# A change to a kernel

A Trainium2 kernel in raw Bass. Each change is traced through the code before it is run; then its result is given, and at the end why.

## The inputs

The reference program's inputs, by name, type and shape:

~~~text
L0_attn_x: float32 [1, 1024, 256]
L0_attn_Wq: float32 [16, 256, 16]
L0_attn_bq: float32 [16, 16]
L0_attn_Wk: float32 [16, 256, 16]
L0_attn_bk: float32 [16, 16]
L0_attn_Wv: float32 [16, 256, 16]
L0_attn_bv: float32 [16, 16]
L0_attn_Wo: float32 [256, 256]
L0_attn_bo: float32 [256]
L0_ffn_router_w: float32 [32, 256]
L0_ffn_router_b: float32 [32]
L0_ffn_gate_w: float32 [32, 192, 256]
L0_ffn_up_w: float32 [32, 192, 256]
L0_ffn_down_w: float32 [32, 256, 192]
L0_ffn_shared_gate_w: float32 [192, 256]
L0_ffn_shared_up_w: float32 [192, 256]
L0_ffn_shared_down_w: float32 [256, 192]
L1_attn_wq: float32 [256, 256]
L1_attn_wk: float32 [256, 256]
L1_attn_wv: float32 [256, 256]
L1_attn_wo: float32 [256, 256]
L1_ffn_w_norm: float32 [256]
L1_ffn_w_router: float32 [256, 32]
L1_ffn_w_gate: float32 [32, 256, 176]
L1_ffn_w_up: float32 [32, 256, 176]
L1_ffn_w_down: float32 [32, 176, 256]
L1_ffn_sw_gate: float32 [256, 704]
L1_ffn_sw_up: float32 [256, 704]
L1_ffn_sw_down: float32 [704, 256]
L1_ffn_w_shared_gate: float32 [256, 1]
~~~

## The kernel

This version passes the check below. Parts that the changes do not touch are left out, as marked.

~~~python
import numpy as np
import concourse.bass as bass
from concourse import mybir
from contextlib import ExitStack
F32 = mybir.dt.float32
BF16 = mybir.dt.bfloat16
I32 = mybir.dt.int32
U32 = mybir.dt.uint32
ALU = mybir.AluOpType
ACT = mybir.ActivationFunctionType
AX = mybir.AxisListType
P = 128
T = 1024
NT = T // P
D = 256
KD = D // P
H = 16
DH = D // H
HG = 4
NG = H // HG
CH = 512
NC = T // CH
TPC = CH // P
E = 32
K = 4
SCALE = DH ** -0.5
LN_EPS = 1e-5
RMS_EPS = 1e-6
BIG = 1.0e30
SKIP = float(1 << 20)
CAP = 128
PARTS = 3
Q_PARTS = ((0, 3, 0), (3, 3, 1), (6, 1, 2))
K_PARTS = ((0, 3), (3, 3), (6, 1))
NPROD = 7
KQ = NPROD * DH
NSH = 2
KX = KQ + NSH
ONES_AT = KQ // 32 * 32
INTER = (192, 176)
SHARED = (192, 704)
HALF = P // 2
FULL = 1
SFULL = tuple(w // P for w in SHARED)
UPC = 2 * FULL + 1
EW = KD * UPC * P + D
TILES = (64, 32)
E0 = (0, TILES[0])
R0 = (0, TILES[0] // 4)
NR = (E, E + 1)
SLOT_TILES = ((0, 2), (2, NT))
RING = 4
SLOTS_AT = D
GATES_AT = D + K
TOKEN_AT = D + 2 * K
W = TOKEN_AT + 1
def exp_steps():
    return [(c, b) for c in range(NC) for b in range(TPC * (c + 1))]
STEPS = exp_steps()
NSTEP = len(STEPS)
def max_units():
    units = []
    for i in range(NT):
        if i >= TPC:
            units += [(0, i, hh, 1, 0, CH) for hh in range(HG)]
        w = (i % TPC + 1) * P
        n = {1: 4, 2: 2, 3: 1, 4: 1}[w // P]
        units += [(1, i, hh, n, (i // TPC) * CH, w) for hh in range(0, HG, n)]
    return units
MAX_UNITS = max_units()
NMAX = len(MAX_UNITS)
CHUNK_UNITS = [sum(u[1] < TPC * (c + 1) for u in MAX_UNITS) for c in range(NC)]
RB = 3
PB = 3
def schedule():
    out = [("max", 0, u) for u in range(CHUNK_UNITS[0])] + [("rows", 0, 0)]
    rest = [("max", 0, u) for u in range(CHUNK_UNITS[0], NMAX)] + [("rows", 0, 1)]
    last = NG * NSTEP
    for st in range(last + 2):
        g, s = divmod(st, NSTEP)
        if s == 0 and g + 1 < NG:
            nxt = [("max", g + 1, u) for u in range(NMAX)]
        more = []
        if g == 0 and s < TPC:
            more = rest[:5]
            rest = rest[5:]
            if s == TPC - 1:
                more += rest
        elif g + 1 < NG:
            more = nxt[:6 if g == 0 else 4]
            nxt = nxt[len(more):]
        if g + 1 < NG:
            for c in range(NC):
                if s == ((6, NSTEP - 2)[c] if g else NSTEP - 2):
                    more.append(("rows", g + 1, c))
        if s == TPC + 3 and g < NG:
            more.append(("turn", NC * g))
        if s == 3 and 0 < g < NG:
            more.append(("turn", NC * g - 1))
        for p in range(2):
            if st < last:
                out.append(("score", st, p))
            out += more[:1]
            more = more[1:]
        if st >= 2:
            out.append(("weigh", st - 2))
        out += more
    return out + [("turn", NC * NG - 1)]
SCHEDULE = schedule()
UNITS = [x for x in SCHEDULE if x[0] in ("max", "rows", "turn")]
UNIT_NO = {x: n for n, x in enumerate(UNITS)}
EMPTIED = [sum(y[0] != "rows" for y in UNITS[:n + 1]) for n in range(len(UNITS))]
ROWS_DONE = [sum(y[0] == "rows" for y in UNITS[:n + 1]) for n in range(len(UNITS))]
DIAGONAL = [b >= TPC * c for c, b in STEPS]
def masked_steps(st):
    g, s = divmod(st, NSTEP)
    return g * sum(DIAGONAL) + sum(DIAGONAL[:s + 1])
NORMS = (("attention0a", TPC), ("attention0b", TPC), ("output0", NT), ("experts0", TPC), ("sum0", NT),
         ("attention1", TPC), ("output1", NT), ("experts1", NT), ("sum1", NT))
SCALED = {name: n + 1 for n, (name, _) in enumerate(NORMS)}
NORMED = {name: sum(t for _, t in NORMS[:n]) for n, (name, _) in enumerate(NORMS)}
DVE_PARTS = ((0, 0), (0, 1))
POOL_PARTS = ((1, 0), (1, 1))
TURNS = tuple(f"{x}{L}" for L in range(2) for x in ("a", "y", "f"))
def turned(tag):
    return KD * TURNS.index(tag)
class Chain:
    def __init__(self, eng, sem):
        self.eng, self.sem, self.n = eng, sem, 0
    def step(self, ins):
        self.n += 1
        ins.then_inc(self.sem, 1)
    def wait(self, back=0):
        self.eng.wait_ge(self.sem, self.n - back)
    def link(self, ins):
        self.step(ins)
        self.wait()
def build(nc, a, out):
    ctx = ExitStack()
    with ctx:
        sems = {}
        def S(name):
            if name not in sems:
                sems[name] = ctx.enter_context(nc.semaphore(name))
            return sems[name]
        def left(L, m, j, part):
            who, those = ("pool", POOL_PARTS) if (m, j) in POOL_PARTS else ("dve", DVE_PARTS)
            return S(f"left{part}_{who}"), len(those) * L + those.index((m, j)) + 1
        def max_rows(eng, L, g, c):
            for j in range(NSH):
                eng.dma_start(QA[KQ + j:KQ + j + 1, HG * g:HG * (g + 1), c * CH:(c + 1) * CH],
                              mT[HG * j:HG * (j + 1), c * CH:(c + 1) * CH]).then_inc(S(f"max_rows{L}_{c}"), 16)
        def take_part(eng, L, m, j, part):
            eng.wait_ge(S(f"parts_p{part}_{L}"), 2 * m + j + 1)
            q = qkf[:, j, m, :]
            eng.tensor_tensor(q if part == 1 else parts[:, j, m, 2, :], q, parts[:, j, m, part - 1, :], ALU.subtract)\
               .then_inc(left(L, m, j, part)[0], 1)
        def sb(name, shape, dt=F32):
            return ctx.enter_context(nc.sbuf_tensor(name, shape, dt))
        qk_parts = [nc.dram_tensor(f"qk_parts{L}", (2, PARTS, DH, H, T), BF16).ap() for L in range(2)]
        slot_rows = [nc.dram_tensor(f"slot_rows{L}", (TILES[L] * P, W), F32).ap() for L in range(2)]
        acc = [[nc.dram_tensor(f"acc{L}_{x}", (T + P, D), F32).ap() for x in range(2)] for L in range(2)]
        xres = sb("xres", [P, NT, D])
        xn = sb("xn", [P, NT, W])
# ... lines 165 to 169 left out
        before = sb("before", [P, P], BF16)
# ... lines 171 to 183 left out
        bias_v = sb("bias_v", [P, D])
        bias_o = sb("bias_o", [P, D])
        cos_t = sb("cos_t", [P, T])
        sin_t = sb("sin_t", [P, T])
        V = sb("V", [P, NT, H, 32])
        w_sgu = sb("w_sgu", [P, KD, 2 * SHARED[1]])
        w_sdn = sb("w_sdn", [P, SFULL[1] + 1, D])
        w_rt = sb("w_rt", [P, KD, E + 1])
        b_rt = sb("b_rt", [P, E])
        w_nm = sb("w_nm", [P, D])
        QA = sb("QA", [P, H, T], BF16)
        KA = sb("KA", [P, H, T], BF16)
        X = sb("X", [P, 10240])
# ... lines 197 to 208 left out
        KAf = KA[:, :, :].rearrange("p h t -> p (h t)").bitcast(F32)
        rows = X[:, 0:RING * W].rearrange("p (r n) -> p r n", r=RING)
        rowsT = X[:, 1088:1600].rearrange("p (r k n) -> p r k n", r=2, k=KD)
        eact = X[:, 1600:2112].rearrange("p (r n) -> p r n", r=2)
# ... lines 213 to 220 left out
        w_rest = KAf[:, RING * EW:RING * (EW + D)].rearrange("p (r n) -> p r n", r=RING)
        empty = sb("empty", [P, W])
        own_first = sb("own_first", [P, RING])
        pause = sb("pause", [P, RING])
# ... lines 225 to 228 left out
        iota_e = sb("iota_e", [P, E])
        iota_t = sb("iota_t", [1, TILES[0]])
        upto = sb("upto", [E, 2, E], BF16)
        upto_n = sb("upto_n", [E, 2 * E], BF16)
# ... lines 233 to 246 left out
        tend = sb("tend", [1, E])
        dest = sb("dest", [P, NT, E])
        slot = sb("slot", [P, NT, K])
        slot_i = sb("slot_i", [P, NT * K], I32)
        texp = X[0:1, 0:TILES[0]]
        texp_i = sb("texp_i", [1, TILES[0]], I32)
        tmap = X[0:1, 1024:1024 + TILES[0] * E]
        ps = ctx.enter_context(nc.psum_tensor("ps", [P, 8, CH], F32))
        block = ctx.enter_context(nc.Block())
        @block.sync
        def _(sp):
            xt = a["x"].rearrange("(t p) d -> p t d", p=P)
            for n in range(NC):
                sp.dma_start(xres[:, n * TPC:(n + 1) * TPC, :], xt[:, n * TPC:(n + 1) * TPC, :])\
                  .then_inc(S(f"x_in{n}"), 16)
            def attention_weights(L):
                sp.dma_start(w_qkv[:, :, :, :], a[f"qkv{L}"].rearrange("a (k p) n -> p a k n", p=P))\
                  .then_inc(S(f"w_qkv{L}"), 16)
            def output_weights(L):
                sp.dma_start(w_o[:, :, :], a[f"wo{L}"].rearrange("(k p) n -> p k n", p=P)).then_inc(S(f"w_o{L}"), 16)
            def row_of(dst, name, sem):
                n = dst.shape[1]
                sp.dma_start(dst[:, :], a[name].rearrange("(o n) -> o n", o=1).broadcast_to([P, n])).then_inc(sem, 16)
            def expert_constants(L):
                n, f = (2 * SFULL[L] + 1) * P, SFULL[L]
                sp.dma_start(w_rt[:, :, 0:NR[L]], a[f"router{L}"].rearrange("(k p) n -> p k n", p=P))\
                  .then_inc(S(f"w_router{L}"), 16)
                sp.dma_start(w_sgu[:, :, 0:n], a[f"sgu{L}"]).then_inc(S(f"w_shared{L}"), 16)
                sp.dma_start(w_sdn[:, 0:f, :], a[f"sdn{L}"][0:f * P, :].rearrange("(c p) n -> p c n", p=P))\
                  .then_inc(S(f"w_shared{L}"), 16)
                sp.dma_start(w_sdn[0:SHARED[L] - f * P, f, :], a[f"sdn{L}"][f * P:SHARED[L], :])\
                  .then_inc(S(f"w_shared{L}"), 16)
            def empty_slots(L, i):
                sp.dma_start(slot_rows[L][i * P:(i + 8) * P, :].rearrange("(t p) d -> p t d", p=P),
                             empty[:, :].rearrange("p (o d) -> p o d", o=1).broadcast_to([P, 8, W]))\
                  .then_inc(S(f"slots_empty{L}"), 16)
            def zero_sums(L):
                sp.dma_start(acc[L][0][T:T + P, :], empty[:, 0:D]).then_inc(S(f"acc_start{L}"), 16)
                sp.dma_start(acc[L][1].rearrange("(t p) d -> p t d", p=P),
                             empty[:, 0:D].rearrange("p (o d) -> p o d", o=1).broadcast_to([P, NT + 1, D]))\
                  .then_inc(S(f"acc_start{L}"), 16)
            attention_weights(0)
            sp.dma_start(bias_qk[:, :, :], a["bqk"]).then_inc(S("bias_qkv"), 16)
            row_of(bias_v, "bv", S("bias_qkv"))
            for L in range(2):
                if L == 1:
                    sp.wait_ge(S("attn_proj0"), NT)
                    attention_weights(1)
                for m in range(KD):
                    for part in range(PARTS):
                        for j in range(2):
                            if part < 2:
                                sp.wait_ge(S(f"parts_p{part + 1}_{L}"), 2 * m + j + 1)
                            else:
                                sp.wait_ge(*left(L, m, j, 2))
                            sp.dma_start(qk_parts[L][j, part, :, 8 * m:8 * (m + 1), :].rearrange("d h t -> h d t"),
                                         parts[:, j, m, part, :]).then_inc(S(f"parts_out{L}"), 16)
                    sp.wait_ge(S(f"parts_out{L}"), 16 * 2 * PARTS * (m + 1))
                    if m == 0:
                        sp.wait_ge(S(f"k_ones{L}"), 1)
                    for g in range(2 * m, 2 * m + 2):
                        hs = slice(HG * g, HG * (g + 1))
                        for r, n, part in Q_PARTS:
                            src = qk_parts[L][0, part:part + 1, :, hs, :].rearrange("o d h t -> o d (h t)")
                            sp.dma_start(QA[DH * r:DH * (r + n), hs, :].rearrange("p h t -> p (h t)"),
                                         src.broadcast_to([n, DH, HG * T])).then_inc(S(f"qa_rows{L}_{g}"), 16)
                        for r, n in K_PARTS:
                            src = qk_parts[L][1, 0:n, :, hs, :].rearrange("r d h t -> (r d) (h t)")
                            sp.dma_start(KA[DH * r:DH * (r + n), hs, :].rearrange("p h t -> p (h t)"), src)\
                              .then_inc(S(f"qa_rows{L}_{g}"), 16)
                if L == 0:
                    row_of(bias_o, "bo", S("bias_o"))
                    row_of(b_rt, "router_b", S("bias_o"))
                    row_of(w_nm, "w_norm", S("bias_o"))
                    sp.dma_start(cos_t[:, :], a["cos"]).then_inc(S("rope"), 16)
                    sp.dma_start(sin_t[:, :], a["sin"]).then_inc(S("rope"), 16)
                    expert_constants(0)
                    sp.wait_ge(S("empty"), 1)
                output_weights(L)
                for g in range(NG):
                    for c in range(NC if g else 0):
                        sp.wait_ge(S(f"maxT{L}"), NC * g + c + 1)
                        max_rows(sp, L, g, c)
                    if L == 0:
                        for i in range(16 * g, 16 * g + 16, 8):
                            empty_slots(0, i)
                        empty_slots(1, 8 * g)
                if L == 0:
                    zero_sums(0)
                    zero_sums(1)
                rest = INTER[L] - P
                def weights_in(r, e):
                    sp.dma_start(w_ex[:, r, :], a[f"ex{L}"][bass.ds(e, 1)].rearrange("o p n -> (o p) n"))\
                      .then_inc(S(f"w_ex_{r}"), 16)
                    sp.dma_start(w_rest[0:rest, r, :], a[f"dn{L}"][bass.ds(e, 1)].rearrange("o p n -> (o p) n"))\
                      .then_inc(S(f"w_rest_{r}"), 16)
                def experts_of(i):
                    if L == 1:
                        return [i + r for r in range(RING)]
                    return [sp.value_load(texp_i[0:1, bass.ds(i + r, 1)], min_val=0, max_val=E - 1)
                            for r in range(RING)]
                sp.wait_ge(S(f"attn_proj{L}"), NT)
                if L == 0:
                    sp.wait_ge(S("tile_expert"), 1)
                for r, e in enumerate(experts_of(0)):
                    weights_in(r, e)
                sp.wait_ge(S(f"sh_sb{L}"), NT)
                sp.dma_start(acc[L][0][0:T, :].rearrange("(t p) d -> p t d", p=P), shout).then_inc(S(f"acc_start{L}"), 16)
                with sp.Fori(RING, TILES[L] - RING + 1, RING) as i0:
                    for r, e in enumerate(experts_of(i0)):
                        sp.wait_ge(S("e_down"), E0[L] + i0 + (r - RING + 1))
                        weights_in(r, e)
                for x in range(2):
                    sp.wait_ge(S(f"added_{x}"), 16 * (E0[L] + TILES[L]) // 2)
                for n in range(NC):
                    for x, dst in enumerate((shout, sum_odd)):
                        sp.dma_start(dst[:, n * TPC:(n + 1) * TPC, :],
                                     acc[L][x][n * CH:(n + 1) * CH, :].rearrange("(t p) d -> p t d", p=P))\
                          .then_inc(S(f"sums_in{L}_{n}"), 16)
                if L == 0:
                    expert_constants(1)
            for n in range(NC):
                sp.wait_ge(S("final"), TPC * (n + 1))
                sp.dma_start(out.rearrange("(t p) d -> p t d", p=P)[:, n * TPC:(n + 1) * TPC, :],
                             xres[:, n * TPC:(n + 1) * TPC, :]).then_inc(S("out"), 16)
            sp.wait_ge(S("out"), 16 * NC)
        @block.gpsimd
        def _(pool):
            ch = Chain(pool, S("pool_own"))
            ch.step(pool.memset(empty[:, 0:TOKEN_AT], 0.0))
            ch.step(pool.iota(empty[:, TOKEN_AT:W].bitcast(I32), pattern=[[0, 1]], base=T, channel_multiplier=1))
            for i in range(NT):
                ch.step(pool.iota(xn[:, i, TOKEN_AT:W].bitcast(I32), pattern=[[0, 1]], base=i * P, channel_multiplier=1))
            ch.step(pool.iota(own_first[:, :], pattern=[[P, RING]], base=0, channel_multiplier=1,
                              allow_small_or_imprecise_dtypes=True))
            for t in (identf, identb, mask_q):
                ch.step(pool.memset(t[:, :], 0.0))
            for t in (before, ones, ones_row):
                ch.step(pool.memset(t[:, :], 1.0))
            ch.step(pool.memset(upto[:, :, :], 1.0))
            ch.step(pool.iota(iota_e[:, :], pattern=[[1, E]], base=0, channel_multiplier=0,
                              allow_small_or_imprecise_dtypes=True))
            ch.step(pool.iota(iota_t[:, :], pattern=[[1, TILES[0]]], base=0, channel_multiplier=0,
                              allow_small_or_imprecise_dtypes=True))
            ch.step(pool.iota(lev[:, :], pattern=[[P, NT]], base=0, channel_multiplier=0,
                              allow_small_or_imprecise_dtypes=True))
            ch.wait()
            pool.memset(empty[:, 0:1], 0.0).then_inc(S("empty"), 1)
            for t in (identf, identb):
                ch.step(pool.affine_select(out=t[:, :], in_=t[:, :], compare_op=ALU.not_equal, fill=1.0,
                                           base=0, pattern=[[-1, P]], channel_multiplier=1))
            ch.step(pool.affine_select(out=mask_q[:, :], in_=mask_q[:, :], compare_op=ALU.is_ge, fill=-BIG,
                                       base=0, pattern=[[-1, P]], channel_multiplier=1))
            ch.step(pool.affine_select(out=before[:, :], in_=before[:, :], compare_op=ALU.is_ge, fill=0.0,
                                       base=-1, pattern=[[1, P]], channel_multiplier=-1))
            for x in range(2):
                ch.step(pool.affine_select(out=upto[:, x, :], in_=upto[:, x, :], compare_op=ALU.is_ge, fill=0.0,
                                           base=x - 1, pattern=[[1, E]], channel_multiplier=-1))
            ch.wait()
            pool.memset(empty[:, 0:1], 0.0).then_inc(S("consts"), 1)
            pool.wait_ge(S("consts"), 1)
            for L in range(2):
                if L == 1:
                    pool.wait_ge(S("e_down"), TILES[0])
                    pool.wait_ge(S("e_seen"), TILES[0])
                pool.memset(KA[ONES_AT:KX, :, :], 1.0).then_inc(S(f"k_ones{L}"), 1)
                pool.wait_ge(S(f"k_ones{L}"), 1)
                for m in range(KD):
                    if L == 1:
                        if m == 0:
                            pool.wait_ge(S("rope"), 32)
                        for j in range(2):
                            n = 2 * m + j
                            pool.wait_ge(S(f"qk_sb{L}"), (n + 1) * NC)
                            if m == 1:
                                pool.wait_ge(S("roped"), n - 1)
                            pool.tensor_tensor(by_cos[:, j, :], qkf[:, j, m, :], cos_t[:, :], ALU.mult)\
                                .then_inc(S("by_cos"), 1)
                    for part in (1, 2):
# ... lines 426 to 431 left out
                pool.memset(V[:, :, :, DH:DH + 1], 1.0).then_inc(S(f"v_pad{L}"), 1)
                for st in range(NG * NSTEP):
                    c, b = STEPS[st % NSTEP]
                    if not DIAGONAL[st % NSTEP]:
                        continue
                    off = b * P - c * CH
                    block_p = probs[:, st % PB, :, off:off + P]
                    pool.wait_ge(S(f"exp{L}"), 2 * st + 2)
                    pool.affine_select(out=block_p, in_=block_p, compare_op=ALU.is_ge, fill=0.0, base=0,
                                       pattern=[[0, HG], [1, P]], channel_multiplier=-1).then_inc(S(f"masked{L}"), 1)
                pool.wait_ge(S(f"slots_empty{L}"), 16 * TILES[L] // 8)
                for i in range(NT):
                    for c, (t0, _) in enumerate(SLOT_TILES):
                        if i == t0:
                            pool.wait_ge(S(f"slot_no{L}"), 2 * (c + 1))
                    for k in range(K):
                        n = i * K + k
                        pool.indirect_dma_start(
                            out=slot_rows[L], out_offset=bass.IndirectOffsetOnAxis(ap=slot_i[:, n:n + 1], axis=0),
                            in_=xn[:, i, :], in_offset=None, bounds_check=TILES[L] * P - 1, oob_is_err=False)\
                            .then_inc(S(f"scattered{L}"), 16)
                def add_rows(blk, r):
                    i = blk * RING + r
                    pool.wait_ge(S("e_sb"), E0[L] + i + 1)
                    pool.tensor_tensor(pause[:, r:r + 1], empty[:, 0:1], empty[:, 1:2], ALU.add).then_inc(S("e_seen"), 1)
                    pool.wait_ge(S(f"acc_start{L}"), 16 * 3)
                    pool.indirect_dma_start(
                        out=acc[L][r % 2], out_offset=bass.IndirectOffsetOnAxis(ap=token[:, r:r + 1], axis=0),
                        in_=erows[:, r % 2, :], in_offset=None,
                        compute_op=ALU.add).then_inc(S(f"added_{r % 2}"), 16)
                for r in range(RING):
                    add_rows(0, r)
                with pool.Fori(1, TILES[L] // RING) as blk:
                    for r in range(RING):
                        add_rows(blk, r)
        @block.tensor
        def _(pe):
            pe.wait_ge(S("consts"), 1)
            def turn_out(tag, n):
                return S("xT_act" if n == 0 else "xT_dve"), turned(tag) + KD
            def transposes(tag, src, ready):
                for n in range(NC):
                    pe.wait_ge(*ready[n])
                    for k in range(KD):
                        for i in range(TPC):
                            mm = pe.transpose(ps[:, KD * n + k, i * P:(i + 1) * P],
                                              src[:, TPC * n + i, k * P:(k + 1) * P], identf[:, :])
                        mm.then_inc(S("turned"), 1)
            for L in range(2):
# ... lines 481 to 499 left out
                for i in range(NT):
                    pe.wait_ge(S(f"qk_sb{L}"), 5 + i // 2)
                    dst = ps[:, 4 + i // 2, i % 2 * D:(i % 2 + 1) * D]
                    for k in range(KD):
                        mm = pe.matmul(dst, xT[:, k, i * P:(i + 1) * P], w_qkv[:, 2, k, :],
                                       start=(k == 0), stop=(k == KD - 1 and L == 1))
                    if L == 0:
                        mm = pe.matmul(dst, ones_row[:, :], bias_v[0:1, :], start=False, stop=True)
                    mm.then_inc(S(f"v_ps{L}"), 1)
                def unit(x):
                    n = UNIT_NO[x]
                    bank = n % RB
                    if n >= RB:
                        if UNITS[n - RB][0] == "rows":
                            pe.wait_ge(S(f"maxT{L}"), ROWS_DONE[n - RB])
                        else:
                            pe.wait_ge(S(f"unit_out{L}"), EMPTIED[n - RB])
                    if x[0] == "max":
                        _, g, u = x
                        _, i, h0, nh, s0, w = MAX_UNITS[u]
                        for j in range(nh):
# ... lines 521 to 524 left out
                            if diag:
                                mm = pe.matmul(ps[:, bank, (j + 1) * w - P:(j + 1) * w], identb[:, :], mask_q[:, :],
                                               start=False, stop=True)
                    elif x[0] == "rows":
                        _, g, c = x
                        pe.wait_ge(S(f"neg_max{L}"), NC * g + c + 1)
# ... lines 531 to 540 left out
                def scores(st, p):
                    g, s = divmod(st, NSTEP)
                    c, b = STEPS[s]
                    off = max(0, b * P - c * CH)
                    if b == 0 and p == 0:
                        pe.wait_ge(S(f"max_rows{L}_{c}"), 16 * NSH * (g + 1))
                    if st >= 1:
# ... lines 548 to 553 left out
                def weigh(st):
                    g, s = divmod(st, NSTEP)
                    c, b = STEPS[s]
                    off = max(0, b * P - c * CH)
                    n = NC * g + c
                    pe.wait_ge(S(f"exp{L}"), 2 * st + 2)
                    if DIAGONAL[s]:
                        pe.wait_ge(S(f"masked{L}"), masked_steps(st))
                    if b == 0 and n >= 1:
                        pe.wait_ge(S(f"pv_sb{L}"), n)
                    for x in range(HG):
# ... lines 565 to 567 left out
                for x in SCHEDULE:
                    if x[0] == "max" and x[2] == 0:
                        pe.wait_ge(S(f"qa_rows{L}_{x[1]}"), 16 * (len(Q_PARTS) + len(K_PARTS)))
                    if x == ("score", 0, 0):
# ... lines 572 to 582 left out
                pe.wait_ge(S(f"w_o{L}"), 16)
                pe.wait_ge(S(f"exp{L}"), 2 * NSTEP * NG)
                if L == 0:
                    pe.wait_ge(S("bias_o"), 48)
                for i in range(NT):
                    if i % TPC == 0:
                        pe.wait_ge(*turn_out(f"y{L}", i // TPC))
                    dst = ps[:, 4 + i // 2, i % 2 * D:(i % 2 + 1) * D]
                    for k in range(KD):
                        mm = pe.matmul(dst, xT[:, k, i * P:(i + 1) * P], w_o[:, k, :],
                                       start=(k == 0), stop=(k == KD - 1 and L == 1))
                    if L == 0:
                        mm = pe.matmul(dst, ones_row[:, :], bias_o[0:1, :], start=False, stop=True)
                    mm.then_inc(S(f"attn_proj{L}"), 1)
                transposes(f"f{L}", xn, [(S("normed"), NORMED["experts0"] + TPC), (S("normed_dve"), TPC)] if L == 0
# ... lines 598 to 611 left out
                def shared_up(u):
                    n, j = divmod(u, nsc)
                    if u >= 2:
                        pe.wait_ge(S(f"s_act{L}"), u - 1)
                    for x in range(2 if j < SFULL[L] else 1):
                        col = (x * SFULL[L] + j if j < SFULL[L] else 2 * SFULL[L]) * P
                        for k in range(KD):
                            mm = pe.matmul(ps[:, 2 * (u % 2) + x, :], w_sgu[:, k, col:col + P],
                                           xT[:, k, n * CH:(n + 1) * CH], start=(k == 0), stop=(k == KD - 1))
                    mm.then_inc(S(f"s_gu{L}"), 1)
# ... lines 622 to 651 left out
                def e_transpose(blk, r, first):
                    i = blk * RING + r
                    pe.wait_ge(S(f"rows_{r}"), 16 * (R0[L] + blk + 1))
                    if not (first and r < 2):
                        pe.wait_ge(S("rowsT"), E0[L] + i - 1)
                    for k in range(KD):
                        mm = pe.transpose(ps[:, r % 2, k * P:(k + 1) * P], rows[:, r, k * P:(k + 1) * P], identf[:, :])
                    mm.then_inc(S("e_tr"), 1)
                def e_up(blk, r, first):
                    i = blk * RING + r
                    pe.wait_ge(S("rowsT"), E0[L] + i + 1)
                    pe.wait_ge(S(f"w_ex_{r}"), 16 * (R0[L] + blk + 1))
                    if not (first and r < 2):
                        pe.wait_ge(S("e_act"), 2 * (E0[L] + i - 1))
                    for m in range(UPC):
                        for k in range(KD):
                            col = (k * UPC + m) * P
                            mm = pe.matmul(ps[:, 2 + r % 2, m * P:(m + 1) * P], w_ex[:, r, col:col + P],
                                           rowsT[:, r % 2, k, :], start=(k == 0), stop=(k == KD - 1))
                    mm.then_inc(S("e_up"), 1)
                def e_down(blk, r, first):
                    i = blk * RING + r
                    pe.wait_ge(S("e_act"), 2 * (E0[L] + i) + 2)
                    pe.wait_ge(S(f"w_rest_{r}"), 16 * (R0[L] + blk + 1))
                    if not (first and r < 2):
                        pe.wait_ge(S("e_sb"), E0[L] + i - 1)
                    pe.matmul(ps[:, 4 + r % 2, 0:D], eact[:, r % 2, 0:P], w_ex[:, r, KD * UPC * P:EW],
                              start=True, stop=False)
                    mm = pe.matmul(ps[:, 4 + r % 2, 0:D], eact[0:erest, r % 2, P:2 * P], w_rest[0:erest, r, :],
                                   start=False, stop=True)
                    mm.then_inc(S("e_down"), 1)
                def e_block(blk, first, last):
                    for r in range(RING):
                        if not (last and r == RING - 1):
                            e_transpose(blk + (r + 1) // RING, (r + 1) % RING, first and r + 1 < RING)
                        e_up(blk, r, first)
                        if not (first and r == 0):
                            e_down(blk + (-1 if r == 0 else 0), (r - 1) % RING, first)
                pe.wait_ge(S(f"dest_done{L}"), 1)
# ... lines 691 to 693 left out
                e_block(0, True, False)
                with pe.Fori(1, TILES[L] // RING - 1) as blk:
                    e_block(blk, False, False)
                e_block(TILES[L] // RING - 1, False, True)
                e_down(TILES[L] // RING - 1, RING - 1, False)
        @block.scalar
        def _(act):
            for L in range(2):
                def xT_copy(tag):
                    for k in range(KD):
                        act.wait_ge(S("turned"), NC * turned(tag) + k + 1)
                        nc.scalar.activation(xT[:, k, 0:CH], ps[:, k, :], ACT.Copy).then_inc(S("xT_act"), 1)
                def norm(i, dst, src):
                    nc.scalar.activation(dst, src, ACT.Identity, bias=shift[:, i:i + 1], scale=rstd[:, i:i + 1])\
                      .then_inc(S("normed"), 1)
# ... lines 709 to 717 left out
                for m in range(KD):
# ... lines 719 to 728 left out
                    for part in range(2):
                        for j in range(2):
                            n = 2 * m + j
                            if part == 0 and L == 0:
                                act.wait_ge(S(f"qk_sb{L}"), (n + 1) * NC)
                            if part == 0 and L == 1:
                                act.wait_ge(S("roped"), n + 1)
                            if part == 1:
# ... lines 737 to 747 left out
                def exps(st, p):
                    c, b = STEPS[st % NSTEP]
                    off = max(0, b * P - c * CH)
                    act.wait_ge(S(f"sc{L}"), 2 * st + p + 1)
                    if p == 0 and st >= PB:
                        act.wait_ge(S(f"pv{L}"), st - PB + 1)
                    nc.scalar.activation(probs[:, st % PB, 2 * p:2 * p + 2, off:CH], ps[:, 4 + 2 * p:6 + 2 * p, off:CH],
                                         ACT.Exp, scale=SCALE).then_inc(S(f"exp{L}"), 1)
                def pv_copy(n):
                    g, c = divmod(n, NC)
                    act.wait_ge(S(f"pv{L}"), NSTEP * g + (TPC if c == 0 else NSTEP))
                    if n >= 2:
                        act.wait_ge(S(f"unit{L}"), UNIT_NO[("turn", n - 2)] + 1)
                    nc.scalar.activation(pv_sb[:, n % 2, :], ps[:, RB, :], ACT.Copy).then_inc(S(f"pv_sb{L}"), 1)
                for x in SCHEDULE:
                    if x[0] == "score":
                        exps(*x[1:])
                    elif x[0] == "rows":
                        _, g, c = x
                        act.wait_ge(S(f"unit{L}"), UNIT_NO[x] + 1)
# ... lines 768 to 774 left out
                    elif x[0] == "weigh":
                        g, s = divmod(x[1], NSTEP)
                        if s in (TPC - 1, NSTEP - 1):
                            pv_copy(NC * g + (s == NSTEP - 1))
                xT_copy(f"y{L}")
                act.wait_ge(S("scaled"), SCALED[f"output{L}"])
# ... lines 781 to 807 left out
                def e_tile(blk, r, first):
                    i = blk * RING + r
                    act.wait_ge(S("e_tr"), E0[L] + i + 1)
                    if not (first and r < 2):
                        act.wait_ge(S("e_up"), E0[L] + i - 1)
                    nc.scalar.activation(rowsT[:, r % 2, :, :].rearrange("p k n -> p (k n)"),
                                         ps[:, r % 2, 0:D], ACT.Copy).then_inc(S("rowsT"), 1)
                def e_silu(blk, r, first):
                    i = blk * RING + r
                    act.wait_ge(S("e_up"), E0[L] + i + 1)
                    if not (first and r < 2):
                        act.wait_ge(S("e_act"), 2 * (E0[L] + i - 1))
                    nc.scalar.activation(esilu[:, r % 2, 0:P], ps[:, 2 + r % 2, 0:P], ACT.Silu).then_inc(S("e_silu"), 1)
                    nc.scalar.activation(esilu[HALF:HALF + erest, r % 2, P:2 * P], ps[0:erest, 2 + r % 2, 2 * P:3 * P],
                                         ACT.Silu).then_inc(S("e_silu"), 1)
                def rows_in(blk, r):
                    act.dma_start(rows[:, r, :], slot_rows[L][bass.ds((blk * RING + r) * P, P), :])\
                       .then_inc(S(f"rows_{r}"), 16)
                def e_block(blk, first, last):
                    for r in range(RING):
                        if not (last and r == RING - 1):
                            e_tile(blk + (r + 1) // RING, (r + 1) % RING, first and r + 1 < RING)
                        e_silu(blk, r, first)
                        if not last:
                            act.wait_ge(S("e_tr"), E0[L] + blk * RING + r + 1)
                            act.wait_ge(S("e_pick"), 2 * (E0[L] + blk * RING + r) + 2)
                            rows_in(blk + 1, r)
# ... lines 835 to 840 left out
                e_block(0, True, False)
                with act.Fori(1, TILES[L] // RING - 1) as blk:
                    e_block(blk, False, False)
                e_block(TILES[L] // RING - 1, False, True)
                act.wait_ge(S("scaled"), SCALED[f"sum{L}"])
                for i in range(NT):
                    norm(i, shout[:, i, :], shout[:, i, :])
        @block.vector
        def _(dve):
# ... lines 850 to 864 left out
            def scales(t0, t1):
                ch.wait()
                for i in range(t0, t1):
                    ch.step(v.bn_aggr(mv[:, i, :], stats[:, i, :]))
                ch.wait()
                inv_sqrt(rstd, mv[:, t0:t1, 1], LN_EPS, t0, t1)
                v.scalar_tensor_tensor(shift[:, t0:t1], mv[:, t0:t1, 0], -1.0, rstd[:, t0:t1], ALU.mult, ALU.mult)\
                 .then_inc(S("scaled"), 1)
# ... lines 873 to 887 left out
            def norm_second_half():
                for i in range(TPC, NT):
                    v.tensor_scalar(xn[:, i, 0:D], xres[:, i, :], mv[:, i, 0:1], rstd[:, i:i + 1],
                                    ALU.subtract, ALU.mult).then_inc(S("normed_dve"), 1)
            def xT_copy(tag):
                for k in range(KD):
                    dve.wait_ge(S("turned"), NC * turned(tag) + KD + k + 1)
                    v.tensor_copy(xT[:, k, CH:T], ps[:, KD + k, :]).then_inc(S("xT_dve"), 1)
            halves = (list(range(0, TPC)), list(range(TPC, NT)))
            for L in range(2):
# ... lines 898 to 905 left out
                for m in range(KD):
                    for j in range(2 if L == 1 else 0):
# ... lines 908 to 910 left out
                        if n == 0:
                            dve.wait_ge(S("rope"), 32)
                        swap = [x ^ 1 for x in range(32)]
                        ch.link(v.stream_shuffle(swapped[:, j, :], q, swap))
                        ch.link(v.tensor_tensor(swapped[:, j, :], swapped[:, j, :], sin_t[:, :], ALU.mult))
                        dve.wait_ge(S("by_cos"), n + 1)
                        v.tensor_tensor(q, by_cos[:, j, :], swapped[:, j, :], ALU.add).then_inc(S("roped"), 1)
# ... lines 918 to 921 left out
                for x in UNITS:
                    n = UNIT_NO[x]
                    if x[0] == "rows":
                        continue
                    dve.wait_ge(S(f"unit{L}"), n + 1)
                    if x[0] == "max":
                        _, g, u = x
                        part, i, h0, nh, _, w = MAX_UNITS[u]
                        v.tensor_reduce(mx[:, part, i, h0:h0 + nh],
                                        ps[:, n % RB, 0:nh * w].rearrange("p (h w) -> p h w", h=nh), AX.X, ALU.max)\
                         .then_inc(S(f"unit_out{L}"), 1)
                        if u + 1 in CHUNK_UNITS:
                            c = CHUNK_UNITS.index(u + 1)
                            its = slice(TPC * c, TPC * (c + 1))
                            dve.wait_ge(S(f"unit_out{L}"), EMPTIED[n])
                            if c == 1:
                                ch.link(v.tensor_tensor(mx[:, 1, its, :], mx[:, 1, its, :], mx[:, 0, its, :], ALU.max))
                            ch.link(v.tensor_scalar(nb[:, its, 0, :], mx[:, 1, its, :], -1.0, None, ALU.mult))
                            v.scalar_tensor_tensor(nb[:, its, 1, :], mx[:, 1, its, :], -1.0, nb[:, its, 0, :],
# ... lines 941 to 959 left out
                if L == 1:
# ... lines 961 to 964 left out
                    for i in range(NT):
                        dve.wait_ge(S("normed"), NORMED["experts1"] + i + 1)
                        v.scalar_tensor_tensor(xn[:, i, 0:D], hb[:, i, :], msq[:, i:i + 1], w_nm[:, :],
                                               ALU.mult, ALU.mult).then_inc(S("xn_f1"), 1)
                xT_copy(f"f{L}")
                if L == 0:
                    dve.wait_ge(S("bias_o"), 48)
                for n, tiles in enumerate(halves):
                    t0, t1 = tiles[0], tiles[-1] + 1
                    dve.wait_ge(S(f"logits_ps{L}"), n + 1)
                    lps = ps[:, 4 + n, 0:TPC * NR[L]].rearrange("p (t e) -> p t e", t=TPC)
                    if L == 0:
                        ch.link(v.tensor_tensor(
                            lg[:, t0:t1, 0:E], lps,
                            b_rt[:, :].rearrange("p (o e) -> p o e", o=1).broadcast_to([P, TPC, E]), ALU.add))
                    else:
                        ch.link(v.tensor_copy(lg[:, t0:t1, :], lps))
                    for i in tiles:
                        ch.step(v.max(top[:, i, :], lg[:, i, 0:E]))
                    ch.wait()
                    for i in tiles:
# ... lines 986 to 991 left out
                    ch.link(v.tensor_tensor(
# ... lines 993 to 995 left out
                        ALU.is_equal))
                    with nc.allow_low_precision(reason="zeros and ones"):
                        v.tensor_reduce(picked[:, t0:t1, :], onehot[:, t0:t1].rearrange("p t k e -> p t e k"), AX.X,
                                        ALU.add).then_inc(S(f"picked{L}"), 1)
# ... lines 1000 to 1002 left out
                def shared_mult(u):
                    n, j = divmod(u, nsc)
                    dve.wait_ge(S(f"s_silu{L}"), u + 1)
                    if j < SFULL[L]:
                        ins = v.tensor_tensor(actv[:, j, n * CH:(n + 1) * CH], ps[:, 2 * (u % 2) + 1, :],
                                              ssilu[:, u % 2, :], ALU.mult)
                    else:
                        up = slice(HALF, HALF + srest)
                        ins = v.tensor_tensor(actv[0:srest, j, n * CH:(n + 1) * CH], ps[up, 2 * (u % 2), :],
                                              ssilu[up, u % 2, :], ALU.mult)
                    ins.then_inc(S(f"s_act{L}"), 1)
# ... lines 1014 to 1062 left out
                if L == 0:
                    m3 = tmap.rearrange("p (i e) -> p i e", i=TILES[0])
                    ch.link(v.tensor_tensor(
                        m3, iota_t[:, :].rearrange("p (i o) -> p i o", o=1).broadcast_to([1, TILES[0], E]),
                        tend[:, :].rearrange("p (o e) -> p o e", o=1).broadcast_to([1, TILES[0], E]), ALU.is_ge))
                    ch.link(v.tensor_reduce(texp, m3, AX.X, ALU.add))
                    v.tensor_scalar(texp_i[:, :], texp, float(E - 1), None, ALU.min).then_inc(S("tile_expert"), 1)
# ... lines 1070 to 1076 left out
                def e_pick(blk, r, first):
                    i = blk * RING + r
                    dve.wait_ge(S(f"rows_{r}"), 16 * (R0[L] + blk + 1))
                    if not (first and L == 0):
                        dve.wait_ge(S(f"added_{r % 2}"), 16 * (E0[L] // 2 + 2 * blk + r // 2 - 1))
                        dve.wait_ge(S("e_seen"), E0[L] + i - RING + 1)
                    v.scalar_tensor_tensor(mine[:, r, :], rows[:, r, SLOTS_AT:GATES_AT], own[:, r:r + 1],
                                           rows[:, r, GATES_AT:TOKEN_AT], ALU.is_equal, ALU.mult).then_inc(S("e_pick"), 1)
                    v.tensor_copy(token[:, r:r + 1], rows[:, r, TOKEN_AT:W].bitcast(I32)).then_inc(S("e_pick"), 1)
                def e_gate(blk, r):
                    i = blk * RING + r
                    dve.wait_ge(S("e_pick"), 2 * (E0[L] + i) + 2)
                    v.tensor_reduce(egate[:, r:r + 1], mine[:, r, :], AX.X, ALU.add).then_inc(S("e_gate"), 1)
                def e_mult(blk, r, first):
                    i = blk * RING + r
                    dve.wait_ge(S("e_silu"), 2 * (E0[L] + i) + 2)
                    if not (first and r < 2):
                        dve.wait_ge(S("e_down"), E0[L] + i - 1)
                    v.tensor_tensor(eact[:, r % 2, 0:P], ps[:, 2 + r % 2, P:2 * P], esilu[:, r % 2, 0:P], ALU.mult)\
                     .then_inc(S("e_act"), 1)
                    up = slice(HALF, HALF + erest)
                    v.tensor_tensor(eact[0:erest, r % 2, P:2 * P], ps[up, 2 + r % 2, 2 * P:3 * P],
                                    esilu[up, r % 2, P:2 * P], ALU.mult).then_inc(S("e_act"), 1)
                def e_out(blk, r, first):
                    i = blk * RING + r
                    dve.wait_ge(S("e_down"), E0[L] + i + 1)
                    dve.wait_ge(S("e_gate"), E0[L] + i + 1)
                    if not (first and r < 2 and L == 0):
                        dve.wait_ge(S(f"added_{r % 2}"), 16 * (E0[L] // 2 + 2 * blk + r // 2))
                    v.tensor_scalar(erows[:, r % 2, :], ps[:, 4 + r % 2, 0:D], egate[:, r:r + 1], None, ALU.mult)\
                     .then_inc(S("e_sb"), 1)
                def e_block(blk, first, last):
                    for r in range(RING):
                        e_pick(blk, r, first)
                        e_mult(blk, r, first)
                        e_gate(blk, r)
                        if not (first and r == 0):
                            e_out(blk + (-1 if r == 0 else 0), (r - 1) % RING, first)
                    if not last:
                        v.tensor_scalar(own[:, :], own[:, :], float(RING * P), None, ALU.add).then_inc(S("own"), 1)
                        dve.wait_ge(S("own"), L * (TILES[0] // RING - 1) + blk + 1)
                last = TILES[L] // RING - 1
                e_block(0, True, False)
                with dve.Fori(1, last) as blk:
# ... lines 1121 to 1131 left out
                scales(0, NT)
                add_normed(f"sum{L}", shout, last=(L == 1))
def kernel(**inputs):
    import concourse.bacc as bacc
# ... lines 1136 to 1144 left out
    d["bv"] = g["L0_attn_bv"].reshape(D)
    d["bo"] = g["L0_attn_bo"]
    d["router_b"] = g["L0_ffn_router_b"]
    d["w_norm"] = g["L1_ffn_w_norm"]
    d["router0"] = g["L0_ffn_router_w"].T
    d["router1"] = np.concatenate([g["L1_ffn_w_router"], g["L1_ffn_w_shared_gate"]], axis=1)
    def up(gate, upw):
        n = gate.shape[-1] // P * P
        fill = [(0, 0)] * (gate.ndim - 1) + [(0, HALF - (gate.shape[-1] - n))]
        both = np.concatenate([gate[..., :n], upw[..., :n], np.pad(gate[..., n:], fill), np.pad(upw[..., n:], fill)],
                              axis=-1)
        return np.swapaxes(both.reshape(both.shape[:-2] + (KD, P, both.shape[-1])), -3, -2)
    def expert(gate, upw, down):
        return np.concatenate([up(gate, upw).reshape(E, P, -1), down[:, :P]], axis=-1)
    down0 = g["L0_ffn_down_w"].transpose(0, 2, 1)
    d["ex0"] = expert(g["L0_ffn_gate_w"].transpose(0, 2, 1), g["L0_ffn_up_w"].transpose(0, 2, 1), down0)
# ... lines 1161 to 1171 left out
    d["cos"] = np.tile(np.cos(ang).T, (P // DH, 1)).astype(np.float32)
    d["sin"] = np.tile((np.sin(ang) * sign).T, (P // DH, 1)).astype(np.float32)
    nc = bacc.Bacc("TRN2", target_bir_lowering=False, num_devices=1)
    arrays, args = {}, {}
    for name, x in d.items():
        x = np.ascontiguousarray(x)
        arrays[f"in_{name}"] = x
        args[name] = nc.dram_tensor(f"in_{name}", x.shape, mybir.dt.from_np(x.dtype), kind="ExternalInput").ap()
    out = nc.dram_tensor("out_x", (T, D), F32, kind="ExternalOutput").ap()
    build(nc, args, out)
    r = run_bass_kernel_spmd(nc, [arrays], core_ids=[0])
    return r.results[0]["out_x"].reshape(1, T, D)
~~~

## The check

Each version is built for the chip and then run in the instruction-level simulator with its race detector on. The run must end, and the outputs must be finite and agree with the reference within bounds. A version can fail by a data race, a semaphore race, a deadlock, NaN or inf, wrong values, a read of memory that it has not written, or a refusal by the build. The simulator fills memory that was never written with NaN and refuses most reads of bytes that still belong to an earlier tile.

## Change 1, to the kernel above

~~~diff
--- before.py
+++ after.py
@@ -55,7 +55,10 @@
 TOKEN_AT = D + 2 * K
 W = TOKEN_AT + 1
 def exp_steps():
-    return [(c, b) for c in range(NC) for b in range(TPC * (c + 1))]
+    out = [(0, b) for b in range(TPC)]
+    for b in range(TPC):
+        out += [(1, b), (1, TPC + b)]
+    return out
 STEPS = exp_steps()
 NSTEP = len(STEPS)
 def max_units():
@@ -73,8 +76,9 @@
 RB = 3
 PB = 3
 def schedule():
-    out = [("max", 0, u) for u in range(CHUNK_UNITS[0])] + [("rows", 0, 0)]
     rest = [("max", 0, u) for u in range(CHUNK_UNITS[0], NMAX)] + [("rows", 0, 1)]
+    out = [("max", 0, u) for u in range(CHUNK_UNITS[0])] + [("rows", 0, 0)] + rest[:0]
+    rest = rest[0:]
     last = NG * NSTEP
     for st in range(last + 2):
         g, s = divmod(st, NSTEP)
@@ -85,13 +89,14 @@
             more = rest[:5]
             rest = rest[5:]
             if s == TPC - 1:
-                more += rest
+                more += rest + nxt[:0]
+                nxt = nxt[0:]
         elif g + 1 < NG:
-            more = nxt[:6 if g == 0 else 4]
+            more = nxt[:5 if g == 0 else 4]
             nxt = nxt[len(more):]
         if g + 1 < NG:
             for c in range(NC):
-                if s == ((6, NSTEP - 2)[c] if g else NSTEP - 2):
+                if s == (6, NSTEP - 2)[c]:
                     more.append(("rows", g + 1, c))
         if s == TPC + 3 and g < NG:
             more.append(("turn", NC * g))
~~~

### Trace

1. The diff, hunk by hunk.
 - `exp_steps`: chunk 1 now runs b = 0, 4, 1, 5, 2, 6, 3, 7 after chunk 0. It touches `STEPS`, `DIAGONAL`, `masked_steps`, the `probs` slots and the semaphores `exp`, `masked` and `pv`.
 - Head of `schedule`: `rest` is built before `out`, with `rest[:0]` and `rest[0:]` added.
 - `more += rest + nxt[:0]` and `nxt = nxt[0:]` at s = 3 of group 0.
 - The slice for group 0 goes from 6 max units a step to 5. It touches the order of `UNITS`, `UNIT_NO`, the PSUM banks n % 3 and the semaphores `unit` and `unit_out`.
 - The place of `("rows", g + 1, c)`: for g = 0, chunk 0 moves from step 10 to step 6. It touches `neg_max`, `maxT` and `max_rows`.

2. New step order. `NSTEP` stays 4 + 8 = 12. Steps 0 to 3 are (0,0) to (0,3). Step 4 is (1,0), 5 is (1,4), 6 is (1,1), 7 is (1,5), 8 is (1,2), 9 is (1,6), 10 is (1,3) and 11 is (1,7). `DIAGONAL` is b >= 4c, so it is true at 0 to 3 and at 5, 7, 9, 11, which is 8 per group as before. Does the pool's count still match what PE waits for? The pool loop skips with `if not DIAGONAL[st % NSTEP]: continue` and increments `masked` once per diagonal step. `masked_steps(st)` sums the same list: at st = 5 it gives 5, and at st = 11 it gives 8. Both sides derive from one list, so the counts agree.

3. Does a `probs` slot get rewritten while pool or PE still uses it? The exponentials wait `pv >= st - PB + 1`, so step 5's write of slot 2 needs pv >= 3, that is, weigh 2 finished. That weigh itself waited `masked >= 3`. For step 8, also slot 2, pv >= 6 covers weigh 5, which waited for masked 5. The chain does not depend on which steps are diagonal, so the slots stay guarded.

4. Accumulation in bank 3. In the new order chunk 1 still begins at b = 0 (step 4, off = 0, all 512 columns) and ends at b = 7 (step 11). The printed guard `if b == 0 and n >= 1: pe.wait_ge(S(f"pv_sb{L}"), n)` therefore still falls on the first matmul of the chunk. `pv_copy` is placed at s = 3 and s = 11 and waits pv = 12g + 4 or 12g + 12, the same boundaries. The matmul lines of `weigh`, with their start and stop flags, are left out; keys keyed on b = 0 and b = 7 would land on the right steps. In `scores`, the wait for `max_rows{L}_{c}` at b = 0, p = 0 still comes at steps 0 and 4.

5. The second hunk. `rest` does not use `out`, and `rest[:0]` is empty while `rest[0:]` is all of it. The start of the schedule is unchanged. The same holds for `nxt[:0]` and `nxt[0:]`; `nxt` is assigned at s = 0 of group 0, before s = 3, so the name exists.

6. Unit counts for the rate change. `MAX_UNITS`: tiles 0 to 3 give 1 + 2 + 4 + 4 = 11. Tiles 4 to 7 give (4 + 1) + (4 + 2) + (4 + 4) + (4 + 4) = 27. So `CHUNK_UNITS` is [11, 38] and `NMAX` is 38. Group 0's `rest` has 27 + 1 = 28 entries: 5 in each of steps 0 to 3, and the last 8 added at step 3.

7. Does `("rows", 1, 0)` at step 6 come after its 11 max units? Group 0 draws `nxt` only from s = 4: 5 after step 4, 10 after step 5, 15 in step 6. The rows entry is appended after step 6's five, so 15 >= 11 and chunk 0 is covered.

8. Does `("rows", 1, 1)` at step 10 come after all 38? Steps 4 to 10 are seven steps at 5 each, so 35. At step 10 `more` is max units 30 to 34 followed by rows (1,1). Units 35, 36 and 37 are drawn at step 11. The emission `out += more[:1]` and `out += more` keeps this order. The old rate of 6 gave 36 after step 9 and the last 2 in step 10, ahead of the rows entry; that margin is gone.

9. What does PE do at that entry? It walks `for x in SCHEDULE` in order, and for a rows unit runs `pe.wait_ge(S(f"neg_max{L}"), NC * g + c + 1)`, which here is 2 + 1 + 1 = 4. DVE prepares `nb` only under `if u + 1 in CHUNK_UNITS`, that is, after u = 10 and u = 37. By then (0,0), (0,1) and (1,0) have been prepared, so `neg_max0` stands at 3. The increment's own line is among those left out, but the printed `nb` writes stand under this condition, and one increment per chunk is what makes the waits 1, 2, 3, 4 meaningful.

10. Can the fourth increment arrive? DVE must first reach max (1, 37), and for every max unit it waits `unit{L} >= n + 1`. Units 35 to 37 are matmuls that PE issues only after passing rows (1,1). The Trainium skill's architecture page says each engine has its own instruction stream and program counter and meets the others only through semaphores, so nothing lets PE step past its blocked wait to those later matmuls. PE waits for DVE, and DVE waits for PE.

11. Could a later group escape or also fail? For g >= 1, 4 units a step from s = 0 give 28 at step 6 (>= 11) and 38 by step 9, before step 10. Those groups are in order. The cycle sits in group 0 of layer 0 and is met first there.

12. Weighing. The reordered diagonal steps, slots and bank 3 hold by the printed waits. The 5-unit slice leaves three max units of group 1 behind the rows unit that needs them, on every schedule, since both orders are fixed in the program. PE stands at `neg_max0 >= 4` with 3 available, DVE stands at `unit0`, and ACT and SP stall behind them. The forecast is a deadlock in layer 0 before any output is written.

Verdict before the run: it deadlocks (chance of passing: 2 in 100).

### Result

The version deadlocked.

~~~text
DeadlockException: Deadlock detected!
simulate(): machine quiescent with 53 timeline(s) still parked — deadlock:
  core 0 I-126: parked on SemWait { wait: SyncWait { sync_type: semaphore, id: 122, ant_name: Some("maxT0"), wait_mode: sem_ge_imm, wait_value: Some(4), wait_reg: None }, receive_overhead_ns: 0 }
  core 0 I-1505: parked on SemWait { wait: SyncWait { sync_type: semaphore, id: 191, ant_name: Some("neg_max0"), wait_mode: sem_ge_imm, wait_value: Some(4), wait_reg: None }, receive_overhead_ns: 29 }
  core 0 I-4578: parked on SemWait { wait: SyncWait { sync_type: semaphore, id: 189, ant_name: Some("unit0"), wait_mode: sem_ge_imm, wait_value: Some(78), wait_reg: None }, receive_overhead_ns: 4 }
  core 0 I-585: parked on SemWait { wait: SyncWait { sync_type: semaphore, id: 168, ant_name: Some("exp0"), wait_mode: sem_ge_imm, wait_value: Some(24), wait_reg: None }, receive_overhead_ns: 35 }
~~~

## Trying a fix

Steps 8 to 10 found it: I-1505 is PE's wait for neg_max0 >= 4, and I-4578, on unit0 >= 78, is DVE's. Three max units must precede ("rows", 1, 1); the empty early slice can supply them, keeping rate 5 and step 10.

~~~diff
--- before.py
+++ after.py
@@ -90,6 +90,6 @@
             rest = rest[5:]
             if s == TPC - 1:
-                more += rest + nxt[:0]
-                nxt = nxt[0:]
+                more += rest + nxt[:3]
+                nxt = nxt[3:]
         elif g + 1 < NG:
             more = nxt[:5 if g == 0 else 4]
~~~

Three units of group 1 come at step 3, after the last rest entry, and seven steps of 5 bring 38 by step 10, ahead of its rows entry; chunk 0 has 18 at step 6. PSUM banks follow the new UNIT_NO. The early units need qa_rows0_1, which SP issues before any wait on maxT0. The left-out flags of weigh and the reuse of mT under the new order remain the main risk. Chance of passing: 88 in 100.

The patched version passed the check.

By the count, 3 + 7 * 5, all 38 max units now precede `("rows", 1, 1)`, and the run no longer deadlocks; the patched version was not run on a chip. The patch cures the fault and keeps rate 5 and step 10; three units of group 1 move to step 3, and each later max unit of that group is drawn three places sooner, so that the last three fall in step 10. One reading was false: `unit0` 78 is not DVE's. The entry is number 77 and DVE has `if x[0] == "rows": continue`; ACT waits `UNIT_NO[x] + 1`. Restoring rate 6 would also mend the order, but was not run.

## Why change 1 failed

The rule is in the code: PE meets its units in program order, so every unit whose result feeds a semaphore wait on PE must stand before that wait. Before the change, group 0's rate of 6 put the last two max units into step 10 ahead of the rows entry. A chip would hang too (not run); the Trainium skill's page on debugging hangs lists an unsatisfiable set of semaphore waits among the usual causes.

The trace in hindsight. Steps 8 to 10 decided it, and they hold: 35 units before the rows entry, a wait for 4 with 3 available, and DVE waiting for units behind that wait. Step 9 rested on the left-out increment of `neg_max`, taken as one per chunk; the unmet wait in the message supports it. Step 4 left the flags in `weigh` open. The patched version keeps the new step order and passes the comparison with the reference, which supports that step's reading without showing the lines. No second fault showed.

To carry over. When a change alters how many units a generated schedule emits per step, recount the running total at each entry that waits for a completed set of them, and check that the whole set stands earlier on the same in-order engine.
